# A change to a kernel

A Trainium2 kernel in raw Bass. Each change is traced through the code before it is run; then its result is given, and at the end why.

## The inputs

The reference program's inputs, by name, type and shape:

~~~text
x: float32 [6250, 256]
src: int32 [100000]
dst: int32 [100000]
edge_attr_64: float32 [100000, 64]
L0_gnn_eps: float32 []
L0_gnn_ee_w1: float32 [64, 256]
L0_gnn_ee_b1: float32 [256]
L0_gnn_ee_w2: float32 [256, 256]
L0_gnn_ee_b2: float32 [256]
L0_gnn_w1: float32 [256, 1024]
L0_gnn_b1: float32 [1024]
L0_gnn_g1: float32 [1024]
L0_gnn_be1: float32 [1024]
L0_gnn_w2: float32 [1024, 1024]
L0_gnn_b2: float32 [1024]
L0_gnn_g2: float32 [1024]
L0_gnn_be2: float32 [1024]
L0_gnn_w3: float32 [1024, 256]
L0_gnn_b3: float32 [256]
L0_gnn_bn_g: float32 [256]
L0_gnn_bn_b: float32 [256]
L1_gnn_W: float32 [256, 256]
L1_gnn_b: float32 [256]
L1_gnn_a_src: float32 [1, 8, 32]
L1_gnn_a_trg: float32 [1, 8, 32]
~~~

## The kernel

This version passes the check below. Parts that the changes do not touch are left out, as marked.

~~~python
from contextlib import ExitStack
import concourse.bass as bass
from concourse import mybir
F32, F16, I32, I16 = mybir.dt.float32, mybir.dt.float16, mybir.dt.int32, mybir.dt.int16
BF16 = mybir.dt.bfloat16
ALU = mybir.AluOpType
ACT = mybir.ActivationFunctionType
AX = mybir.AxisListType.X
PE, DVE = mybir.EngineType.PE, mybir.EngineType.DVE
P = 128
N, D, E, ED, H = 6250, 256, 100000, 64, 1024
TN = 125
NT = N // TN
CB = 4
BE = CB * P
RING = 4
NB = -(-E // (BE * RING)) * RING
NBP = NB + RING
NCH = NBP * CB
KH, KD = H // P, D // P
HEADS, HD = 8, 32
TW = D + HEADS
# ... lines 23 to 27 left out
PG = 5
# ... lines 29 to 31 left out
def build(nc, t, out):
    with ExitStack() as ctx:
        keep = Memory(nc, ctx)
        dram = {
            "h0": nc.dram_tensor("h0_scratch", (N, D), F32, kind="Internal").ap(),
# ... lines 37 to 43 stand in the diff
            ("acc", [P, NT, 2 * D], F32),
            ("ident", [P, P], F32), ("iota16", [P, TN], F16),
            ("negbase", [P, NT], F32), ("nodeid", [P, NT], F32),
# ... lines 47 to 64 left out
        maxima, selfmax, ctrg, x1_tail = edges1(nc, t, dram, sb, keep)
        finish(nc, t, dram, sb, maxima, selfmax, ctrg, x1_tail, out)
class Memory:
    def __init__(self, nc, ctx):
        self.nc, self.ctx, self.sems = nc, ctx, []
    def sb(self, name, shape, dt):
        return self.ctx.enter_context(self.nc.sbuf_tensor(name, shape, dt))
    def ps(self, name, shape, dt=F32):
        return self.ctx.enter_context(self.nc.psum_tensor(name, shape, dt))
    def sem(self, name):
        self.sems.append(self.ctx.enter_context(self.nc.semaphore(name)))
        return self.sems[-1]
def prepare(nc, t, dram, sb):
    with ExitStack() as ctx:
# ... lines 79 to 110 left out
        sched_sb = m.sb("sched_sb", [half, 2, 2], I32)
# ... lines 112 to 131 left out
        dve_chain = m.sem("p_dve_chain")
        sched_ready = m.sem("sched_ready")
        stored = m.sem("p_stored")
# ... lines 135 to 143 left out
        def _(sp):
            for i in range(NT // XL):
                sp.dma_start(xall[:, i * XL:(i + 1) * XL, :], x_v[:, i * XL:(i + 1) * XL, :]).then_inc(ld_x[i], 16)
            sp.dma_start(drow[:], t["dst_flat"].rearrange("(p j e) -> p j e", p=half, j=2)).then_inc(ld_dst, 16)
# ... lines 148 to 150 left out
            with sp.Fori(0, NT // PG // 2) as i:
                for u in range(2):
                    tiles = bass.ds((2 * i + u) * PG, PG)
                    sp.wait_ge(h0_ready, 1)
                    sp.sem_inc(h0_ready, -1)
                    sp.dma_start(h0_v[:, tiles, :], h0[:, u]).then_inc(h0_stored[u], 16)
                    sp.wait_ge(tb_ready, 1)
                    sp.sem_inc(tb_ready, -1)
# ... lines 159 to 169 stand in the diff
        @block.gpsimd
        def _(pool):
# ... lines 172 to 177 left out
            for k in range(KD + KH // 2, KD + KH):
                raw = splits[k][0]
                pool.tensor_scalar(raw, raw, WS, wneg[:, k:k + 1], ALU.mult, ALU.add).then_inc(centred, 1)
            pool.memset(acc[:, 0:NT // 2, :], 0.0)
        @block.scalar
        def _(act):
# ... lines 184 to 201 left out
            def high(i, u):
# ... lines 203 to 206 left out
                act.activation(tb[:, u, :, 0:D], xall[:, bass.ds(i * PG, PG), :], ACT.Copy).then_inc(hi_ready, 1)
# ... lines 208 to 243 left out
        def _(dve):
# ... lines 245 to 249 left out
            dve.tensor_copy(sb["iota16"][:], icol[:, 0:TN]).then_inc(dve_chain, 1)
            dve.wait_ge(dve_chain, 1)
            dve.sem_inc(dve_chain, -1)
            dve.tensor_copy(sb["negbase"][:], ineg[:]).then_inc(dve_chain, 1)
# ... lines 254 to 261 left out
            dve.tensor_scalar(sb["ident"][:], idiag[:], 0.0, None, ALU.is_equal).then_inc(dve_chain, 1)
# ... lines 263 to 278 left out
            dve.scalar_tensor_tensor(out=nmr[:], in0=mv[:, :, 0], scalar=-1.0, in1=rstd[:],
                                     op0=ALU.mult, op1=ALU.mult).then_inc(coef_ready, 1)
            dve.wait_ge(ld_small, 96)
            dve.tensor_scalar(sb["epscol"][:], sb["epscol"][:], 2.0, None, ALU.add).then_inc(dve_chain, 1)
# ... lines 283 to 290 left out
            dve.tensor_tensor(sb["ewb"][:], ebr[:], ebh[:], ALU.subtract).then_inc(dve_chain, 1)
# ... lines 292 to 296 left out
            for j in range(2):
                dve.tensor_reduce(ext[:, j:j + 1], drow[:, j, :], AX, ALU.min).then_inc(dve_chain, 1)
                dve.wait_ge(dve_chain, 1)
                dve.sem_inc(dve_chain, -1)
                dve.tensor_reduce(ext[:, 2 + j:3 + j], drow[:, j, :], AX, ALU.max).then_inc(dve_chain, 1)
                dve.wait_ge(dve_chain, 1)
                dve.sem_inc(dve_chain, -1)
            dve.tensor_tensor(cmp_[:], ext[:].unsqueeze(2).broadcast_to([half, 4, NT - 1]),
                              thr[0:half, :].unsqueeze(1).broadcast_to([half, 4, NT - 1]), ALU.is_ge).then_inc(dve_chain, 1)
            dve.wait_ge(dve_chain, 1)
            dve.sem_inc(dve_chain, -1)
# ... lines 308 to 317 stand in the diff
                dve.tensor_tensor(xall[:, bass.ds(i * PG, PG), :], h0[:, u], b2bc[:].unsqueeze(1).broadcast_to([TN, PG, D]),
                                  ALU.add).then_inc(t_ready, 1)
            def low(i, u):
                dve.wait_ge(hi_ready, 1)
                dve.sem_inc(hi_ready, -1)
                dve.tensor_tensor(tb[:, u, :, D:2 * D], xall[:, bass.ds(i * PG, PG), :], tb[:, u, :, 0:D],
                                  ALU.subtract).then_inc(tb_ready, 1)
# ... lines 325 to 342 left out
            dve.tensor_reduce(wsum[:, done:KD + KH], w12[:, done:KD + KH, :], AX, ALU.add).then_inc(dve_chain, 1)
            dve.wait_ge(dve_chain, 1)
            dve.sem_inc(dve_chain, -1)
            dve.tensor_scalar(wneg[:], wsum[:], -WS / H, None, ALU.mult).then_inc(dve_chain, 1)
# ... lines 347 to 349 left out
            for raw, hi, lo in [w3s] + splits:
                dve.wait_ge(whi_ready, 1)
                dve.sem_inc(whi_ready, -1)
                dve.tensor_tensor(lo, raw, hi, ALU.subtract)
    return range(m.sems[0].num, m.sems[-1].num + 1)
def one_hot16(dve, out, iota16, dsts, negbase, b, tile, passed=None):
    for k in range(CB):
        ins = dve.tensor_scalar(out[:, k, :], iota16[:], dsts[:, bass.ds(CB * (b + 1) + k, 1)],
                                negbase[:, bass.ds(tile, 1)], ALU.subtract, ALU.is_equal)
# ... lines 359 to 373 stand in the diff
        acc, iota16, negbase, ewa, ewb = sb["acc"], sb["iota16"], sb["negbase"], sb["ewa"], sb["ewb"]
# ... lines 375 to 381 stand in the diff
        eah = m.sb("eah", [ED + 2, 2, BE], F16)
        rh = m.sb("rh", [P, 2, CB, D], F16)
        rl = m.sb("rl", [P, 2, CB, D], F16)
        hot = m.sb("hot", [P, 3, CB, TN], F16)
        mlp_ps = m.ps("mlp_ps", [P, 2, CB, D])
        sum_ps = m.ps("sum_ps", [TN, 3, 2 * D])
# ... lines 388 to 390 left out
        ld_tab = m.sem("ld_tab")
        cleared = m.sem("cleared")
        idx_ready = [m.sem(f"idx_ready{s}") for s in range(RING)]
        rows_ready = [m.sem(f"rows_ready{s}") for s in range(RING)]
# ... lines 395 to 403 left out
        rows_free = m.sem("rows_free")
        x_chain = m.sem("x_chain")
        hot_ready = m.sem("hot_ready")
        sum_done = m.sem("sum_done")
        sum_free = m.sem("sum_free")
        xhot_ready = m.sem("xhot_ready")
        xsum_done = m.sem("xsum_done")
        chain_sem = m.sem("e_chain")
        block = ctx.enter_context(nc.Block())
# ... lines 413 to 419 stand in the diff
                sp.dma_start(ea[ED:P, s, :], eb).then_inc(ea_ready[s], 16)
            load(0, 0)
            sp.sem_inc(ea_free, 1)
            with sp.Fori(0, NB // RING) as i:
# ... lines 424 to 428 left out
        def _(pool):
            pool.dma_start(dsts[:], t["dst_cols"]).then_inc(ld_dst, 16)
            pool.memset(eah[ED:ED + 2, :, :], 1.0).then_inc(ones_ready, 1)
            with pool.Fori(0, NB // RING):
                for s in range(RING):
                    pool.wait_ge(idx_ready[s], 1)
                    pool.sem_inc(idx_ready[s], -1)
                    for k in range(CB):
# ... lines 437 to 439 left out
                        ).then_inc(rows_ready[s], 16)
        @block.scalar
        def _(act):
# ... lines 443 to 450 left out
            act.activation(zero, iota16[:, 0:1].broadcast_to([P, (NT - NT * 3 // 4) * 2 * D]), ACT.Copy, scale=0.0).then_inc(cleared, 1)
# ... lines 452 to 462 left out
        def _(pe):
# ... lines 464 to 472 left out
            def sums(out, h, ring, s):
                for k in range(CB):
# ... lines 475 to 478 left out
                    ins = pe.matmul(out[:, D:2 * D], lhs, rl[:, s, k, :], start=False, stop=(k == CB - 1), skip_group_check=True)
                return ins
            pe.wait_ge(ld_tab, 16)
            pe.wait_ge(ones_ready, 1)
            pe.sem_inc(ones_ready, -1)
# ... lines 484 to 490 stand in the diff
                    lo, end = tiles[u]
# ... lines 492 to 497 left out
                    pe.wait_ge(rows_ready[u], 16 * CB * (i + 1))
                    sums(sum_ps[:, s, :], s, u, s).then_inc(sum_done, 1)
                    with pe.If(end > lo + 1):
                        with pe.Fori(lo + 1, end):
                            pe.wait_ge(xhot_ready, 1)
                            pe.sem_inc(xhot_ready, -1)
                            sums(sum_ps[:, 2, :], 2, u, s).then_inc(xsum_done, 1)
                    pe.matmul(used_ps[:], ewa[:, 0:1], ewa[:, 0:1], start=True, stop=True).then_inc(r_free, 1)
                    pe.matmul(used_ps[:], ewa[:, 0:1], ewa[:, 0:1], start=True, stop=True).then_inc(rows_free, 1)
        @block.vector
        def _(dve):
            def low_parts(s):
                dve.wait_ge(ea_high, 2)
                dve.sem_inc(ea_high, -2)
                dve.tensor_tensor(eab[ED:P, s, :], ea[ED:P, s, :], eab[ED:P, s, :], ALU.subtract).then_inc(ea_split, 1)
            def add(s, lo):
                dve.wait_ge(chain_sem, 1)
                dve.sem_inc(chain_sem, -1)
                dve.wait_ge(sum_done, 1)
                dve.sem_inc(sum_done, -1)
                a = acc[0:TN, bass.ds(lo, 1), :].rearrange("p a c -> p (a c)")
                dve.tensor_tensor(a, a, sum_ps[:, s, :], ALU.add).then_inc(sum_free, 1)
            def main_hot(b, row, lo):
                one_hot16(dve, hot[:, row], iota16, dsts, negbase, b, lo)
            def extra_hot(b, x):
                one_hot16(dve, hot[:, 2], iota16, dsts, negbase, b, x).then_inc(xhot_ready, 1)
            def add_extra(x):
                dve.wait_ge(xsum_done, 1)
                dve.sem_inc(xsum_done, -1)
                ax = acc[0:TN, bass.ds(x, 1), :].rearrange("p a c -> p (a c)")
                dve.tensor_tensor(ax, ax, sum_ps[:, 2, :], ALU.add).then_inc(x_chain, 1)
                dve.wait_ge(x_chain, 1)
                dve.sem_inc(x_chain, -1)
            def indices(b, s):
                dve.tensor_copy(idx[:, s, :], srcs[:, bass.ds(CB * b, CB)]).then_inc(idx_ready[s], 1)
            def main_hot(b, s, lo):
                one_hot16(dve, hot[:, s], iota16, dsts, negbase, b, lo, chain_sem).then_inc(hot_ready, 1)
            def low_activations(s):
                dve.wait_ge(r_high, 1)
                dve.sem_inc(r_high, -1)
                dve.scalar_tensor_tensor(out=rl[:, s].rearrange("p k d -> p (k d)"), in0=mlp_ps[:, s].rearrange("p k d -> p (k d)"),
                                         scalar=0.0, in1=rh[:, s].rearrange("p k d -> p (k d)"),
                                         op0=ALU.max, op1=ALU.subtract).then_inc(r_split, 1)
            def advance(b, s, ring, lo, end, following):
# ... lines 542 to 552 left out
                with dve.Else():
# ... lines 554 to 556 left out
                    main_hot(b + 1, 1 - s, following)
                dve.wait_ge(rows_free, 1)
                dve.sem_inc(rows_free, -1)
                indices(b - 1 + RING, ring)
            dve.wait_ge(ld_dst, 16)
            dve.wait_ge(ld_tab, 16)
# ... lines 563 to 569 stand in the diff
            dve.memset(acc[:, NT // 2:NT * 3 // 4, :], 0.0).then_inc(chain_sem, 1)
            dve.wait_ge(chain_sem, 1)
            dve.sem_inc(chain_sem, -1)
# ... lines 573 to 579 stand in the diff
                        advance(b, s, u - 1, *tiles[u], tiles[u + 2][0])
                    else:
                        with dve.If(i > 0):
                            advance(b, s, RING - 1, *tiles[u], tiles[u + 2][0])
                        with dve.Else():
# ... lines 585 to 591 stand in the diff
                    extra_hot(NB - 1, x)
                    add_extra(x)
def nodes(nc, t, dram, sb, stale):
    with ExitStack() as ctx:
# ... lines 596 to 644 left out
        def sem(n):
            return m.sem("n_" + n)
# ... lines 647 to 674 left out
        def one(ap, i):
# ... lines 676 to 685 left out
        def has(i, back, ahead=0):
            return not isinstance(i, int) or 0 <= i + ahead - back < NT
        block = ctx.enter_context(nc.Block())
        @block.sync
        def _(sp):
# ... lines 691 to 722 left out
        def _(pool):
# ... lines 724 to 748 left out
        def _(pe):
# ... lines 750 to 855 left out
        def _(act):
# ... lines 857 to 926 left out
        def _(dve):
# ... lines 928 to 1026 left out
            def body(i, p):
                if has(i, 0):
                    dve.wait_ge(hh_ready, 1)
                    dve.sem_inc(hh_ready, -1)
                    dve.scalar_tensor_tensor(out=hl[:], in0=h_ps, scalar=1.0 / WS, in1=hh[:],
                                             op0=ALU.mult, op1=ALU.subtract).then_inc(h_split, 1)
# ... lines 1033 to 1047 left out
                if has(i, 3):
# ... lines 1049 to 1052 left out
                    dve.scalar_tensor_tensor(out=o[:], in0=y_ps[0:TN, 0:D], scalar=1.0 / WS, in1=hx[:, 0, :],
                                             op0=ALU.mult, op1=ALU.add).then_inc(chain_sem, 1)
# ... lines 1055 to 1062 left out
                if has(i, 3):
# ... lines 1064 to 1066 left out
                    dve.tensor_tensor(o[:], o[:], bc["bn_g"][:], ALU.mult).then_inc(chain_sem, 1)
                    dve.wait_ge(chain_sem, 1)
                    dve.sem_inc(chain_sem, -1)
                if has(i, 4):
# ... lines 1071 to 1076 left out
                    dve.tensor_tensor(prow[:], p_ps, baug[:], ALU.add).then_inc(chain_sem, 1)
# ... lines 1078 to 1081 left out
                    dve.tensor_copy(sb["st"][0:TN, bass.ds(i - 4, 1), :].rearrange("p a c -> p (a c)"), prow[:, D:AW]).then_inc(st_kept, 1)
                if has(i, 3):
                    dve.tensor_tensor(o[:], o[:], bc["bn_b"][:], ALU.add).then_inc(chain_sem, 1)
# ... lines 1085 to 1088 left out
                    dve.scalar_tensor_tensor(out=x1[:], in0=o[:], scalar=0.0, in1=hx[:, 1, :],
                                             op0=ALU.max, op1=ALU.add).then_inc(chain_sem, 1)
# ... lines 1091 to 1096 left out
def split3(dve, chain_sem, x, parts, rest):
# ... lines 1098 to 1100 left out
    dve.tensor_tensor(rest, x, parts[0], ALU.subtract).then_inc(chain_sem, 1)
# ... lines 1102 to 1106 left out
    dve.tensor_tensor(parts[2], rest, parts[1], ALU.subtract).then_inc(chain_sem, 1)
    dve.wait_ge(chain_sem, 1)
    dve.sem_inc(chain_sem, -1)
# ... lines 1110 to 1116 stand in the diff
    with ExitStack() as ctx:
        m = Memory(nc, ctx)
        acc, iota16, negbase, nodeid, ident, st = (
# ... lines 1120 to 1128 stand in the diff
        rest = m.sb("rest", [TN, NT, HEADS], F32)
        smax = m.sb("smax", [P, HEADS], F32)
        eself = m.sb("eself", [TN, NT, HEADS], F32)
        pself = m.sb("pself", [TN, NT, HEADS], F32)
        hs = m.sb("hs", [TN, D], F32)
# ... lines 1134 to 1140 stand in the diff
        smax_col = m.sb("smax_col", [HEADS, 1], F32)
# ... lines 1142 to 1151 stand in the diff
        diag_ready, smax_done = m.sem("diag_ready"), m.sem("smax_done")
        trg_ready = m.sem("trg_ready")
        self_in, self_exp = m.sem("self_in"), m.sem("self_exp")
# ... lines 1155 to 1161 stand in the diff
        ht_done, ht_free = m.sem("ht_done"), m.sem("ht_free")
        e_ready, d_ready, p_ready = m.sem("e_ready"), m.sem("d_ready"), m.sem("p_ready")
        feat_ready = m.sem("feat_ready")
        sum_done = m.sem("a_sum_done")
        xhot_ready = m.sem("a_xhot_ready")
        xsum_done = m.sem("a_xsum_done")
        chain_sem = m.sem("a_chain")
        LAST = NB // RING - 1
        def rounds(eng, body):
            for u in range(RING):
                body(0, u)
            with eng.Fori(1, LAST) as i:
                for u in range(RING):
                    body(i, u)
            for u in range(RING):
# ... lines 1177 to 1193 stand in the diff
                sp.dma_start(acc[0:TN, tiles, TW:2 * D], x1_v[:, tiles, 0:fits]).then_inc(ld_x1, 16)
                sp.dma_start(x1_tail[:, tiles, :], x1_v[:, tiles, fits:D]).then_inc(ld_x1, 16)
            def load_self(tile):
                sp.dma_start(hs[:], tab_v[:, bass.ds(tile, 1), 0:D].rearrange("p a c -> p (a c)")).then_inc(hs_ready, 16)
# ... lines 1198 to 1208 stand in the diff
                load_x1(bass.ds(i, 1))
            sp.wait_ge(hs_free, 1)
            sp.sem_inc(hs_free, -1)
            load_self(LAST)
            load_x1(slice(LAST, LAST + 1))
            sp.wait_ge(ld_x1, 32 * (LAST + 2))
        @block.gpsimd
        def _(pool):
            pool.dma_start(dsts[:], t["dst_cols"]).then_inc(ld_dst, 16)
            pool.wait_ge(ld_idx, 16)
            for b in range(NB):
                if b >= RING:
                    pool.wait_ge(rows_free, b - RING + 1)
                for k in range(CB):
                    c = CB * b + k
                    pool.indirect_dma_start(
                        rows[:, b % RING, k, :], None, dram["tab1"],
                        bass.IndirectOffsetOnAxis(ap=srcs[:, c:c + 1], axis=0),
                    ).then_inc(rows_ready[b % RING], 16)
        @block.scalar
# ... lines 1229 to 1236 stand in the diff
                for h in heads:
                    f = slice(h * HD, (h + 1) * HD)
                    ins = act.activation(hs[:, f], hs[:, f], ACT.Copy,
                                         scale=pself[:, bass.ds(tile, 1), h:h + 1].rearrange("p a c -> p (a c)"))
# ... lines 1241 to 1243 left out
                act.wait_ge(hs_ready, 16)
                act.sem_inc(hs_ready, -16)
# ... lines 1246 to 1251 stand in the diff
            scaled(NT - 1, range(HEADS))
# ... lines 1253 to 1258 stand in the diff
                        loaded()
                    scaled(i, range(HEADS)[3 * (u - 1):3 * u])
            rounds(act, body)
        @block.tensor
        def _(pe):
# ... lines 1264 to 1276 left out
            def sums(out, h, row):
                for k in range(CB):
                    ins = pe.matmul(out[:], hot[:, h, k, :], feat[:, row, k, :], start=(k == 0), stop=(k == CB - 1))
                return ins
            def other_sums(row, lo, end):
                with pe.If(end > lo + 1):
                    with pe.Fori(lo + 1, end):
                        pe.wait_ge(xhot_ready, 1)
# ... lines 1285 to 1294 stand in the diff
            pe.wait_ge(smax_in, 1)
            pe.sem_inc(smax_in, -1)
            pe.transpose(sum_ps[0][0:HEADS, 0:TN], part[:], ident[0:TN, 0:TN]).then_inc(smax_turned, 1)
            pe.wait_ge(diag_ready, 1)
            pe.sem_inc(diag_ready, -1)
            pe.matmul(sum_ps[1][:, 0:HEADS], ones[:, 0:TN], diag[:], start=True, stop=True).then_inc(smax_done, 1)
            pe.wait_ge(ld_tab, 16)
# ... lines 1302 to 1333 stand in the diff
                ins.then_inc(chain_sem, 1)
                dve.wait_ge(chain_sem, 1)
                dve.sem_inc(chain_sem, -1)
# ... lines 1337 to 1344 stand in the diff
                    with dve.Fori(lo + 1, end) as x:
# ... lines 1346 to 1384 stand in the diff
                add(2, x)
            settled(dve.tensor_reduce(part[:], st[0:TN, :, 0:HEADS].rearrange("p t h -> p h t"), AX, ALU.max))
# ... lines 1387 to 1392 stand in the diff
            settled(dve.memset(trg[96:KT, 0, :, 0:HEADS], FAR))
            dve.wait_ge(smax_turned, 1)
            dve.sem_inc(smax_turned, -1)
            settled(dve.tensor_reduce(smax_col[:], sum_ps[0][0:HEADS, 0:TN], AX, ALU.max))
# ... lines 1397 to 1403 stand in the diff
            dve.wait_ge(smax_done, 1)
            dve.sem_inc(smax_done, -1)
            settled(dve.tensor_copy(smax[0:TN, :], sum_ps[1][:, 0:HEADS]))
            settled(dve.tensor_tensor(ctrg[:], st[0:TN, :, HEADS:TC], smax[0:TN, :].unsqueeze(1).broadcast_to([TN, NT, HEADS]), ALU.add))
            settled(leaky(dve, ctrg[:], ctrg[:]))
            split3(dve, chain_sem, ctrg[:], [trg[0:TN, q, :, HEADS:TC] for q in range(3)], rest[:])
            dve.sem_inc(trg_ready, 1)
# ... lines 1411 to 1455 stand in the diff
                            add_extra(end - 1)
                            with dve.If(end > lo + 2):
                                with dve.Fori(lo + 1, end - 1) as x:
                                    extra_hot(b - 1, x)
                                    add_extra(x)
                        with dve.Else():
                            usual()
# ... lines 1463 to 1481 stand in the diff
            with dve.If(end > lo + 1):
                with dve.Fori(lo + 1, end) as x:
                    extra_hot(NB - 1, x)
                    add_extra(x)
            add_self(LAST)
    return maxima, selfmax, ctrg, x1_tail
def finish(nc, t, dram, sb, maxima, selfmax, ctrg, x1_tail, out):
    with ExitStack() as ctx:
# ... lines 1490 to 1493 left out
        mx = m.sb("mx", [P, 1], F32)
# ... lines 1495 to 1497 left out
        FB = 5
# ... lines 1499 to 1510 left out
        def _(sp):
            out_v = out.rearrange("(t p) c -> p t c", p=TN)
            for i in range(steps):
                tiles = slice(i * FB, (i + 1) * FB)
                sp.wait_ge(out_ready[i % 2], i // 2 + 1)
                for rows in (slice(0, HALF), slice(HALF, TN)):
                    sp.dma_start(out_v[rows, tiles, :], acc[rows, tiles, 0:D]).then_inc(out_stored, 16)
            sp.wait_ge(out_stored, 32 * steps)
        @block.scalar
        def _(act):
# ... lines 1521 to 1524 left out
        def _(pe):
            pe.wait_ge(mx_ready, 1)
            pe.sem_inc(mx_ready, -1)
            pe.transpose(turn_ps[:], mx[:], ident[:]).then_inc(turned, 1)
# ... lines 1529 to 1532 left out
        def _(pool):
            fits = 2 * D - TW
            for i in range(1, steps, 2):
                tiles = slice(i * FB, (i + 1) * FB)
                a = acc[0:TN, tiles, 0:D]
                pool.wait_ge(normed, (i + 1) // 2)
                pool.tensor_tensor(a[:, :, 0:fits], a[:, :, 0:fits], acc[0:TN, tiles, TW:2 * D], ALU.add)
                pool.tensor_tensor(a[:, :, fits:D], a[:, :, fits:D], x1_tail[:, tiles, :], ALU.add).then_inc(out_ready[1], 1)
        @block.vector
        def _(dve):
            def settled(ins):
                ins.then_inc(chain_sem, 1)
# ... lines 1545 to 1551 stand in the diff
            dve.sem_inc(turned, -1)
            dve.tensor_reduce(mrow[:], turn_ps[:], AX, ALU.max).then_inc(mrow_ready, 1)
            dve.wait_ge(top_done, 1)
            dve.sem_inc(top_done, -1)
            settled(dve.tensor_copy(top[:], top_ps[:]))
# ... lines 1557 to 1564 left out
            for i in range(steps):
                tiles = slice(i * FB, (i + 1) * FB)
                a = acc[0:TN, tiles, 0:D]
                a4 = a.rearrange("p t (h f) -> p t h f", h=HEADS)
                ins = dve.tensor_tensor(a4, a4, g[:, tiles, :].unsqueeze(3).broadcast_to([TN, FB, HEADS, HD]), ALU.mult)
                if i % 2:
                    ins.then_inc(normed, 1)
                else:
                    settled(ins)
                    dve.tensor_tensor(a[:, :, 0:fits], a[:, :, 0:fits], acc[0:TN, tiles, TW:2 * D], ALU.add)
                    dve.tensor_tensor(a[:, :, fits:D], a[:, :, fits:D], x1_tail[:, tiles, :], ALU.add).then_inc(out_ready[0], 1)
# ... lines 1576 to 1605 left out
~~~

## The check

Each version is built for the chip and then run in the instruction-level simulator with its race detector on. The run must end, and the outputs must be finite and agree with the reference within bounds. A version can fail by a data race, a semaphore race, a deadlock, NaN or inf, wrong values, a read of memory that it has not written, or a refusal by the build. The simulator fills memory that was never written with NaN and refuses most reads of bytes that still belong to an earlier tile.

## Change 1, to the kernel above

~~~diff
--- before.py
+++ after.py
@@ -37,7 +37,7 @@
             "tab0": nc.dram_tensor("tab0_scratch", (N, 2 * D), F16, kind="Internal").ap(),
             "tab1": nc.dram_tensor("tab1_scratch", (N, TW), F32, kind="Internal").ap(),
             "x1": nc.dram_tensor("x1_scratch", (N, D), F32, kind="Internal").ap(),
-            "sched": nc.dram_tensor("sched_scratch", (2, NBP + 4), I32, kind="Internal").ap(),
+            "sched": nc.dram_tensor("sched_scratch", (NBP + 4, 2), I32, kind="Internal").ap(),
         }
         sb = {}
         for name, shape, dt in [
@@ -159,11 +159,9 @@
                     sp.dma_start(tb_v[:, tiles, :], tb[:, u]).then_inc(tb_stored[u], 16)
             sp.wait_ge(sched_ready, 1)
             sp.sem_inc(sched_ready, -1)
-            for part in range(2):
-                row = dram["sched"][part]
-                sp.dma_start(row[1:NBP + 1].rearrange("(p j) -> p j", j=2), sched_sb[:, part, :]).then_inc(stored, 16)
-                sp.dma_start(row[0:1].unsqueeze(0), sched_sb[0:1, part, 0:1]).then_inc(stored, 16)
-            sp.wait_ge(stored, 64)
+            sp.dma_start(dram["sched"][1:NBP + 1].rearrange("(p j) c -> p j c", j=2), sched_sb[:]).then_inc(stored, 16)
+            sp.dma_start(dram["sched"][0:1], sched_sb[0:1, 0, :]).then_inc(stored, 16)
+            sp.wait_ge(stored, 32)
             for u in range(2):
                 sp.wait_ge(h0_stored[u], 16)
                 sp.wait_ge(tb_stored[u], 16)
@@ -308,10 +306,10 @@
             dve.tensor_reduce(tile[:], cmp_[:], AX, ALU.add).then_inc(dve_chain, 1)
             dve.wait_ge(dve_chain, 1)
             dve.sem_inc(dve_chain, -1)
-            dve.tensor_copy(sched_sb[:, 0, :], tile[:, 0:2]).then_inc(dve_chain, 1)
+            dve.tensor_copy(sched_sb[:, :, 0], tile[:, 0:2]).then_inc(dve_chain, 1)
             dve.wait_ge(dve_chain, 1)
             dve.sem_inc(dve_chain, -1)
-            dve.tensor_scalar(sched_sb[:, 1, :], tile[:, 2:4], 1.0, None, ALU.add).then_inc(sched_ready, 1)
+            dve.tensor_scalar(sched_sb[:, :, 1], tile[:, 2:4], 1.0, None, ALU.add).then_inc(sched_ready, 1)
             def summed(i, u):
                 dve.wait_ge(norm_ready, 1)
                 dve.sem_inc(norm_ready, -1)
@@ -359,15 +357,13 @@
         if passed is not None and k == 0:
             ins.then_inc(passed, 1)
     return ins
-def tiles_of(nc, engine, table, b, n):
+def spans_of(nc, engine, table, b, n):
     why = "the schedule counts the tile bounds that a dst has passed: 0 to NT - 1, and one more for ends"
-    both = []
-    for part, least in ((0, 0), (1, 1)):
-        _, v = nc.values_load_multi_w_load_instructions(
-            table[0:1, part, bass.ds(b + 1, n)], engines=[engine], min_val=least, max_val=NT - 1 + part,
-            skip_runtime_bounds_check_because=why)
-        both.append(v)
-    return list(zip(*both))
+    _, v = nc.values_load_multi_w_load_instructions(
+        table[0:1, bass.ds(b + 1, n), :].rearrange("a n c -> a (n c)"), engines=[engine], min_val=0, max_val=NT,
+        skip_runtime_bounds_check_because=why)
+    return [(nc.s_assert_within(v[2 * j], 0, NT - 1, skip_runtime_bounds_check_because=why),
+             nc.s_assert_within(v[2 * j + 1], 1, NT, skip_runtime_bounds_check_because=why)) for j in range(n)]
 def edges0(nc, t, dram, sb):
     with ExitStack() as ctx:
         m = Memory(nc, ctx)
@@ -375,7 +371,7 @@
         srcs = m.sb("srcs", [P, NCH], I32)
         dsts = m.sb("dsts", [P, NCH + CB], F32)
         idx = m.sb("idx", [P, RING, CB], I32)
-        table = m.sb("table0", [1, 2, NBP + 4], I32)
+        table = m.sb("table0", [1, NBP + 4, 2], I32)
         rows = m.sb("rows", [P, RING, CB, 2 * D], F16)
         ea = m.sb("ea", [P, 2, BE], F32)
         eab = m.sb("eab", [P, 2, BE], F16)
@@ -413,7 +409,7 @@
         @block.sync
         def _(sp):
             sp.dma_start(srcs[:], t["src_cols"]).then_inc(ld_idx, 16)
-            sp.dma_start(table[:, :, 0:NBP + 1], dram["sched"][:, 0:NBP + 1].unsqueeze(0)).then_inc(ld_tab, 16)
+            sp.dma_start(table[:, 0:NBP + 1, :], dram["sched"][0:NBP + 1, :].unsqueeze(0)).then_inc(ld_tab, 16)
             def load(b, s):
                 eb = t["edge_t"][bass.ds(b, 1)].rearrange("a d e -> (a d) e")
                 sp.dma_start(ea[0:ED, s, :], eb).then_inc(ea_ready[s], 16)
@@ -484,7 +480,7 @@
             pe.sem_inc(sum_free, 2)
             edge_mlp(0)
             with pe.Fori(0, NB // RING) as i:
-                tiles = tiles_of(nc, PE, table, RING * i, RING)
+                tiles = spans_of(nc, PE, table, RING * i, RING)
                 for u in range(RING):
                     b, s = RING * i + u, u % 2
                     edge_mlp(1 - s)
@@ -563,7 +559,7 @@
             dve.wait_ge(ld_idx, 16)
             for b in range(RING):
                 indices(b, b)
-            main_hot(0, 0, tiles_of(nc, DVE, table, 0, 1)[0][0])
+            main_hot(0, 0, spans_of(nc, DVE, table, 0, 1)[0][0])
             dve.wait_ge(chain_sem, 1)
             dve.sem_inc(chain_sem, -1)
             low_parts(0)
@@ -573,7 +569,7 @@
             dve.wait_ge(cleared, 1)
             dve.sem_inc(cleared, -1)
             with dve.Fori(0, NB // RING) as i:
-                tiles = tiles_of(nc, DVE, table, RING * i - 1, RING + 2)
+                tiles = spans_of(nc, DVE, table, RING * i - 1, RING + 2)
                 for u in range(RING):
                     b, s = RING * i + u, u % 2
                     if u:
@@ -585,7 +581,7 @@
                             low_parts(1 - s)
                             low_activations(s)
                             main_hot(b + 1, 1 - s, tiles[u + 2][0])
-            lo, end = tiles_of(nc, DVE, table, NB - 1, 1)[0]
+            lo, end = spans_of(nc, DVE, table, NB - 1, 1)[0]
             add((NB - 1) % 2, lo)
             with dve.If(end > lo + 1):
                 with dve.Fori(lo + 1, end) as x:
@@ -1110,7 +1106,7 @@
 def leaky(dve, out, x):
     return dve.scalar_tensor_tensor(out=out, in0=x, scalar=SLOPE, in1=x, op0=ALU.mult, op1=ALU.max)
 def edges1(nc, t, dram, sb, keep):
-    maxima = keep.sb("maxima", [P, CB, HEADS], F32)
+    maxima = keep.sb("maxima", [P, RING, CB, HEADS], F32)
     selfmax = keep.sb("selfmax", [TN, 1], F32)
     ctrg = keep.sb("ctrg", [TN, NT, HEADS], F32)
     x1_tail = keep.sb("x1_tail", [TN, NT, D - (2 * D - TW)], F32)
@@ -1120,9 +1116,10 @@
             sb["acc"], sb["iota16"], sb["negbase"], sb["nodeid"], sb["ident"], sb["st"])
         KT = TN + 1
         TC = 2 * HEADS
+        PAIR = RING // 2
         srcs = m.sb("a_srcs", [P, NCH], I32)
         dsts = m.sb("a_dsts", [P, NCH + CB], F32)
-        table = m.sb("table1", [1, 2, NBP + 4], I32)
+        table = m.sb("table1", [1, NBP + 4, 2], I32)
         dstb = m.sb("dstb", [P, RING, BE], I32)
         nid = m.sb("nid", [P, NT], F32)
         trg = m.sb("trg", [P, 3, NT, TC], BF16)
@@ -1134,7 +1131,7 @@
         rows = m.sb("a_rows", [P, RING, CB, TW], F32)
         hot_t = m.sb("hot_t", [P, RING + 1, BE], BF16)
         hot = m.sb("a_hot", [P, RING + 1, CB, TN], F32)
-        e = m.sb("e", [P, 2, CB, HEADS], F32)
+        e = m.sb("e", [P, RING, CB, HEADS], F32)
         d = m.sb("d", [P, 2, CB, HEADS], F32)
         feat = m.sb("feat", [P, RING, CB, TW], F32)
         part = m.sb("part", [TN, HEADS], F32)
@@ -1142,10 +1139,12 @@
         diag = m.sb("diag", [HEADS, HEADS], F32)
         ones = m.sb("a_ones", [HEADS, P], F32)
         tiny = m.sb("a_tiny", [1, 1], F32)
+        spare = m.sb("a_spare", [1, 1], F32)
         ht_ps = [m.ps(f"ht{s}_ps", [P, CB, TC]) for s in range(2)]
         used_ps = m.ps("a_used_ps", [1, 1])
         sum_ps = [m.ps(f"sum{s}_ps", [TN, TW]) for s in range(3)]
         p_ps = m.ps("p_ps", [P, CB, HEADS])
+        iota_ps = m.ps("iota_ps", [P, TN])
         ld_idx, ld_dst, ld_tab = m.sem("a_ld_idx"), m.sem("a_ld_dst"), m.sem("a_ld_tab")
         ld_x1 = m.sem("ld_x1")
         smax_in, smax_turned = m.sem("smax_in"), m.sem("smax_turned")
@@ -1155,7 +1154,7 @@
         hs_ready, hs_scaled, hs_free = m.sem("hs_ready"), m.sem("hs_scaled"), m.sem("hs_free")
         rows_ready = [m.sem(f"a_rows_ready{s}") for s in range(RING)]
         rows_free = m.sem("a_rows_free")
-        dstb_ready = [m.sem(f"dstb_ready{s}") for s in range(RING)]
+        dstb_ready = [m.sem(f"dstb_ready{h}") for h in range(2)]
         dstb_free = m.sem("dstb_free")
         hot_t_ready = m.sem("hot_t_ready")
         xhot_t_ready, xhot_t_free = m.sem("xhot_t_ready"), m.sem("xhot_t_free")
@@ -1177,17 +1176,25 @@
                 body(LAST, u)
         def has(i, u, ahead):
             return not isinstance(i, int) or 0 <= RING * i + u + ahead < NB
+        def await_(eng, sem, i, u, k=0, n=1):
+            if isinstance(i, int):
+                eng.wait_ge(sem, 1)
+                eng.sem_inc(sem, -1)
+            else:
+                eng.wait_ge(sem, n * u + k + 1)
+                if (u, k) == (RING - 1, n - 1):
+                    eng.sem_inc(sem, -n * RING)
         block = ctx.enter_context(nc.Block())
         @block.sync
         def _(sp):
             sp.dma_start(srcs[:], t["src_cols"]).then_inc(ld_idx, 16)
-            dst_rows = t["dst_flat"].rearrange("(b e) -> b e", e=BE)
-            def load(b, s):
-                sp.dma_start(dstb[:, s, :], dst_rows[bass.ds(b, 1)].broadcast_to([P, BE])).then_inc(dstb_ready[s], 16)
+            dst_rows = t["dst_flat"].rearrange("(b r e) -> b (r e)", r=PAIR, e=BE)
+            def load(pair, h):
+                sp.dma_start(dstb[:, h * PAIR:(h + 1) * PAIR, :].rearrange("p r e -> p (r e)"),
+                             dst_rows[bass.ds(pair, 1)].broadcast_to([P, PAIR * BE])).then_inc(dstb_ready[h], 16)
             load(0, 0)
-            sp.dma_start(table[:, :, 0:NBP + 1], dram["sched"][:, 0:NBP + 1].unsqueeze(0)).then_inc(ld_tab, 16)
-            for s in range(1, RING):
-                load(s, s)
+            sp.dma_start(table[:, 0:NBP + 1, :], dram["sched"][0:NBP + 1, :].unsqueeze(0)).then_inc(ld_tab, 16)
+            load(1, 1)
             x1_v, fits = dram["x1"].rearrange("(t p) c -> p t c", p=TN), 2 * D - TW
             tab_v = dram["tab1"].rearrange("(t p) c -> p t c", p=TN)
             def load_x1(tiles):
@@ -1198,11 +1205,11 @@
             load_self(NT - 1)
             load_x1(slice(LAST + 1, NT))
             with sp.Fori(0, LAST) as i:
-                for u in range(RING):
+                for h in range(2):
                     sp.wait_ge(dstb_free, 1)
                     sp.sem_inc(dstb_free, -1)
-                    load(RING * (i + 1) + u, u)
-                    if u == 0:
+                    load(2 * (i + 1) + h, h)
+                    if h == 0:
                         sp.wait_ge(hs_free, 1)
                         sp.sem_inc(hs_free, -1)
                         load_self(i)
@@ -1229,8 +1236,6 @@
         def _(act):
             act.activation(tiny[:], sb["lneps"][0:1, :], ACT.Exp)
             def exponents(s, row):
-                act.wait_ge(d_ready, 1)
-                act.sem_inc(d_ready, -1)
                 act.activation(feat[:, row, :, D:TW], d[:, s], ACT.Exp)
                 act.activation(p_ps[:], d[:, s], ACT.Exp).then_inc(p_ready, 1)
             def scaled(tile, heads):
@@ -1246,6 +1251,8 @@
             act.wait_ge(self_in, 1)
             act.sem_inc(self_in, -1)
             act.activation(pself[:], eself[:], ACT.Exp).then_inc(self_exp, 1)
+            act.wait_ge(d_ready, 1)
+            act.sem_inc(d_ready, -1)
             exponents(0, 0)
             act.wait_ge(self_exp, 1)
             loaded()
@@ -1253,6 +1260,7 @@
             def body(i, u):
                 s = u % 2
                 if has(i, u, 1):
+                    await_(act, d_ready, i, u)
                     exponents(1 - s, (u + 1) % RING)
                 if u:
                     if u == 1:
@@ -1285,10 +1293,6 @@
                         pe.sem_inc(xhot_ready, -1)
                         sums(sum_ps[2], RING, row).then_inc(xsum_done, 1)
             def prepared(s, row, lo, end):
-                pe.wait_ge(hot_t_ready, 1)
-                pe.sem_inc(hot_t_ready, -1)
-                pe.wait_ge(ht_free, 1)
-                pe.sem_inc(ht_free, -1)
                 targets(ht_ps[s], row, lo, True)
                 other_targets(ht_ps[s], lo, end)
                 pe.matmul(used_ps[:], ident[:, 0:1], ident[:, 0:1], start=True, stop=True).then_inc(ht_done, 1)
@@ -1302,32 +1306,36 @@
             pe.wait_ge(trg_ready, 1)
             pe.sem_inc(trg_ready, -1)
             pe.sem_inc(ht_free, 2)
-            early = tiles_of(nc, PE, table, 0, 3)
+            early = spans_of(nc, PE, table, 0, 3)
             for b in range(3):
+                pe.wait_ge(hot_t_ready, 1)
+                pe.sem_inc(hot_t_ready, -1)
+                pe.wait_ge(ht_free, 1)
+                pe.sem_inc(ht_free, -1)
                 prepared(b % 2, b, *early[b])
-            def body_of(tiles):
+            def body_of(spans):
                 def body(i, u):
                     s = u % 2
                     if has(i, u, -1):
-                        other_sums((u - 1) % RING, *tiles[u])
-                    pe.wait_ge(feat_ready, 1)
-                    pe.sem_inc(feat_ready, -1)
-                    pe.sem_inc(rows_free, 1)
+                        other_sums((u - 1) % RING, *spans[u])
+                    await_(pe, feat_ready, i, u)
                     sums(sum_ps[s], u, u).then_inc(sum_done, 1)
                     if has(i, u, 3):
-                        prepared(1 - s, (u + 3) % RING, *tiles[u + 4])
+                        await_(pe, hot_t_ready, i, u)
+                        await_(pe, ht_free, i, u)
+                        prepared(1 - s, (u + 3) % RING, *spans[u + 4])
                 return body
-            one = tiles_of(nc, PE, table, -1, RING + 4)
+            one = spans_of(nc, PE, table, -1, RING + 4)
             for u in range(RING):
                 body_of(one)(0, u)
             with pe.Fori(1, LAST) as i:
-                tiles = tiles_of(nc, PE, table, RING * i - 1, RING + 4)
+                spans = spans_of(nc, PE, table, RING * i - 1, RING + 4)
                 for u in range(RING):
-                    body_of(tiles)(i, u)
-            one = tiles_of(nc, PE, table, RING * LAST - 1, RING + 4)
+                    body_of(spans)(i, u)
+            one = spans_of(nc, PE, table, RING * LAST - 1, RING + 4)
             for u in range(RING):
                 body_of(one)(LAST, u)
-            other_sums((NB - 1) % RING, *tiles_of(nc, PE, table, NB - 1, 1)[0])
+            other_sums((NB - 1) % RING, *spans_of(nc, PE, table, NB - 1, 1)[0])
         @block.vector
         def _(dve):
             def settled(ins):
@@ -1337,8 +1345,9 @@
             def node_hot(slot, row, tile):
                 return dve.tensor_scalar(hot_t[0:KT, slot, :], dstb[0:KT, row, :], nid[0:KT, bass.ds(tile, 1)], None, ALU.is_equal)
             def first_hot(row, lo):
-                dve.wait_ge(dstb_ready[row], 16)
-                dve.sem_inc(dstb_ready[row], -16)
+                if row % PAIR == 0:
+                    dve.wait_ge(dstb_ready[row // PAIR], 16)
+                    dve.sem_inc(dstb_ready[row // PAIR], -16)
                 node_hot(row, row, lo).then_inc(hot_t_ready, 1)
             def other_hots(row, lo, end):
                 with dve.If(end > lo + 1):
@@ -1346,39 +1355,29 @@
                         dve.wait_ge(xhot_t_free, 1)
                         dve.sem_inc(xhot_t_free, -1)
                         node_hot(RING, row, x).then_inc(xhot_t_ready, 1)
-            def summed(u, s, turns):
-                dve.wait_ge(rows_ready[u], 16 * CB * turns)
-                dve.wait_ge(ht_done, 1)
-                dve.sem_inc(ht_done, -1)
-                dve.tensor_tensor(e[:, s], rows[:, u, :, D:TW], ht_ps[s][:, :, 0:HEADS], ALU.add).then_inc(e_ready, 1)
-            def bent(s):
-                dve.wait_ge(e_ready, 1)
-                dve.sem_inc(e_ready, -1)
-                leaky(dve, e[:, s], e[:, s]).then_inc(e_ready, 1)
-            def shifted(s):
-                dve.wait_ge(e_ready, 1)
-                dve.sem_inc(e_ready, -1)
-                dve.tensor_tensor(d[:, s], e[:, s], ht_ps[s][:, :, HEADS:TC], ALU.subtract).then_inc(d_ready, 1)
-                dve.tensor_tensor(maxima[:], maxima[:], e[:, s], ALU.max).then_inc(ht_free, 1)
+            def summed(u, s):
+                return dve.tensor_tensor(e[:, u], rows[:, u, :, D:TW], ht_ps[s][:, :, 0:HEADS], ALU.add)
+            def shifted(u, s):
+                return dve.tensor_tensor(d[:, s], e[:, u], ht_ps[s][:, :, HEADS:TC], ALU.subtract)
             def weighted(u):
-                dve.wait_ge(p_ready, 1)
-                dve.sem_inc(p_ready, -1)
                 p = p_ps[:].unsqueeze(3).broadcast_to([P, CB, HEADS, HD])
-                dve.tensor_tensor(feat[:, u, :, 0:D].rearrange("p k (h f) -> p k h f", h=HEADS),
-                                  rows[:, u, :, 0:D].rearrange("p k (h f) -> p k h f", h=HEADS), p, ALU.mult).then_inc(feat_ready, 1)
+                return dve.tensor_tensor(feat[:, u, :, 0:D].rearrange("p k (h f) -> p k h f", h=HEADS),
+                                         rows[:, u, :, 0:D].rearrange("p k (h f) -> p k h f", h=HEADS), p, ALU.mult)
             def add(slot, tile):
                 a = acc[0:TN, bass.ds(tile, 1), 0:TW].rearrange("p a c -> p (a c)")
-                settled(dve.tensor_tensor(a, a, sum_ps[slot][:], ALU.add))
+                return dve.tensor_tensor(a, a, sum_ps[slot][:], ALU.add)
             def add_self(tile):
                 dve.wait_ge(hs_scaled, 1)
                 dve.sem_inc(hs_scaled, -1)
                 a = acc[0:TN, bass.ds(tile, 1), 0:D].rearrange("p a c -> p (a c)")
-                settled(dve.tensor_tensor(a, a, hs[:], ALU.add))
-                dve.sem_inc(hs_free, 1)
-            def main_hot(b, row, lo):
-                one_hot16(dve, hot[:, row], iota16, dsts, negbase, b, lo)
+                dve.tensor_tensor(a, a, hs[:], ALU.add).then_inc(hs_free, 1)
+            def edge_hot(slot, b, tile):
+                at = dsts[:, bass.ds(CB * (b + 1), CB)].unsqueeze(2).broadcast_to([P, CB, TN])
+                return dve.scalar_tensor_tensor(out=hot[:, slot], in0=at, scalar=negbase[:, bass.ds(tile, 1)],
+                                                in1=iota_ps[:].unsqueeze(1).broadcast_to([P, CB, TN]),
+                                                op0=ALU.add, op1=ALU.is_equal)
             def extra_hot(b, x):
-                one_hot16(dve, hot[:, RING], iota16, dsts, negbase, b, x).then_inc(xhot_ready, 1)
+                edge_hot(RING, b, x).then_inc(xhot_ready, 1)
             def add_extra(x):
                 dve.wait_ge(xsum_done, 1)
                 dve.sem_inc(xsum_done, -1)
@@ -1387,6 +1386,7 @@
             dve.sem_inc(smax_in, 1)
             dve.memset(ones[:], 1.0)
             dve.memset(maxima[:], FAR)
+            dve.tensor_copy(iota_ps[:], iota16[:])
             dve.memset(nid[96:KT, :], float(N))
             settled(dve.memset(trg[0:KT], 0.0))
             dve.tensor_copy(nid[0:TN, :], nodeid[0:TN, :])
@@ -1397,7 +1397,7 @@
             settled(dve.tensor_scalar(diag[:], ident[0:HEADS, 0:HEADS], smax_col[:], None, ALU.mult))
             dve.sem_inc(diag_ready, 1)
             dve.wait_ge(ld_tab, 16)
-            early = tiles_of(nc, DVE, table, 0, 3)
+            early = spans_of(nc, DVE, table, 0, 3)
             first_hot(0, early[0][0])
             first_hot(1, early[1][0])
             split3(dve, chain_sem, st[0:TN, :, HEADS:TC], [trg[0:TN, q, :, 0:HEADS] for q in range(3)], rest[:])
@@ -1411,45 +1411,54 @@
             dve.sem_inc(xhot_t_free, 1)
             other_hots(0, *early[0])
             other_hots(1, *early[1])
+            dve.sem_inc(dstb_free, 1)
             settled(dve.tensor_tensor(eself[:], st[0:TN, :, 0:HEADS], st[0:TN, :, HEADS:TC], ALU.add))
             settled(leaky(dve, eself[:], eself[:]))
             dve.tensor_reduce(selfmax[:], eself[:].rearrange("p t h -> p (t h)"), AX, ALU.max)
             settled(dve.tensor_tensor(eself[:], eself[:], ctrg[:], ALU.subtract))
             dve.sem_inc(self_in, 1)
             dve.wait_ge(ld_dst, 16)
-            summed(0, 0, 1)
-            bent(0)
-            main_hot(0, 0, early[0][0])
-            shifted(0)
+            dve.wait_ge(rows_ready[0], 16 * CB)
+            dve.wait_ge(ht_done, 1)
+            dve.sem_inc(ht_done, -1)
+            settled(summed(0, 0))
+            settled(leaky(dve, e[:, 0], e[:, 0]))
+            shifted(0, 0).then_inc(d_ready, 1)
+            edge_hot(0, 0, early[0][0]).then_inc(ht_free, 1)
             first_hot(2, early[2][0])
             other_hots(2, *early[2])
             dve.wait_ge(self_exp, 1)
             settled(dve.tensor_copy(acc[0:TN, :, D:TW], pself[:]))
-            dve.sem_inc(dstb_free, 3)
-            def body_of(tiles):
+            def body_of(spans):
                 def body(i, u):
-                    b, s = RING * i + u, u % 2
+                    b, s, following = RING * i + u, u % 2, (u + 1) % RING
                     def usual():
-                        if has(i, u, 1):
-                            summed((u + 1) % RING, 1 - s, i + (u + 1) // RING + 1)
-                        weighted(u)
-                        if has(i, u, 1):
-                            bent(1 - s)
-                            main_hot(b + 1, (u + 1) % RING, tiles[u + 2][0])
-                        if has(i, u, -1):
-                            dve.sem_inc(dstb_free, 1)
-                        if has(i, u, 3):
-                            first_hot((u + 3) % RING, tiles[u + 4][0])
-                        if has(i, u, 1):
-                            shifted(1 - s)
                         if u == 0:
                             add_self(i - 1 if not isinstance(i, int) or i else NT - 1)
+                        if has(i, u, 1):
+                            dve.wait_ge(rows_ready[following], 16 * CB * (i + (u + 1) // RING + 1))
+                            await_(dve, ht_done, i, u)
+                            summed(following, 1 - s).then_inc(e_ready, 1)
+                        await_(dve, p_ready, i, u)
+                        weighted(u).then_inc(feat_ready, 1)
+                        if has(i, u, 1):
+                            await_(dve, e_ready, i, u, 0, 2)
+                            leaky(dve, e[:, following], e[:, following]).then_inc(e_ready, 1)
+                        if has(i, u, 3):
+                            first_hot((u + 3) % RING, spans[u + 4][0])
+                        if has(i, u, 1):
+                            await_(dve, e_ready, i, u, 1, 2)
+                            shifted(following, 1 - s).then_inc(d_ready, 1)
+                            edge_hot(following, b + 1, spans[u + 2][0]).then_inc(rows_free, 1)
+                        if u == 2:
+                            dve.tensor_tensor(maxima[:], maxima[:], e[:], ALU.max)
                         if has(i, u, -1):
-                            dve.wait_ge(sum_done, 1)
-                            dve.sem_inc(sum_done, -1)
-                            add(1 - s, tiles[u][0])
+                            await_(dve, sum_done, i, u)
+                            add(1 - s, spans[u][0]).then_inc(ht_free, 1)
+                        else:
+                            dve.memset(spare[:], 0.0).then_inc(ht_free, 1)
                     if has(i, u, -1):
-                        lo, end = tiles[u]
+                        lo, end = spans[u]
                         with dve.If(end > lo + 1):
                             extra_hot(b - 1, end - 1)
                             usual()
@@ -1463,19 +1472,21 @@
                     else:
                         usual()
                     if has(i, u, 3):
-                        other_hots((u + 3) % RING, *tiles[u + 4])
+                        other_hots((u + 3) % RING, *spans[u + 4])
+                        if u % PAIR == 0 and has(i, u, 3 + RING):
+                            dve.sem_inc(dstb_free, 1)
                 return body
-            one = tiles_of(nc, DVE, table, -1, RING + 4)
+            one = spans_of(nc, DVE, table, -1, RING + 4)
             for u in range(RING):
                 body_of(one)(0, u)
             with dve.Fori(1, LAST) as i:
-                tiles = tiles_of(nc, DVE, table, RING * i - 1, RING + 4)
+                spans = spans_of(nc, DVE, table, RING * i - 1, RING + 4)
                 for u in range(RING):
-                    body_of(tiles)(i, u)
-            one = tiles_of(nc, DVE, table, RING * LAST - 1, RING + 4)
+                    body_of(spans)(i, u)
+            one = spans_of(nc, DVE, table, RING * LAST - 1, RING + 4)
             for u in range(RING):
                 body_of(one)(LAST, u)
-            lo, end = tiles_of(nc, DVE, table, NB - 1, 1)[0]
+            lo, end = spans_of(nc, DVE, table, NB - 1, 1)[0]
             dve.wait_ge(sum_done, 1)
             dve.sem_inc(sum_done, -1)
             add((NB - 1) % 2, lo)
@@ -1545,7 +1556,7 @@
                 dve.wait_ge(chain_sem, 1)
                 dve.sem_inc(chain_sem, -1)
             settled(dve.memset(ones[:], 1.0))
-            settled(dve.tensor_reduce(mx[:], maxima[:].rearrange("p k h -> p (k h)"), AX, ALU.max))
+            settled(dve.tensor_reduce(mx[:], maxima[:].rearrange("p r k h -> p (r k h)"), AX, ALU.max))
             settled(dve.tensor_tensor(mx[0:TN, :], mx[0:TN, :], selfmax[:], ALU.max))
             dve.sem_inc(mx_ready, 1)
             dve.wait_ge(turned, 1)
~~~

### Trace

**Step 1. The hunks.**
- Schedule: `sched` becomes (NBP+4, 2); two DMAs replace four, and `stored` is awaited at 32. `tile` feeds stride-2 columns of `sched_sb`.
- `spans_of` replaces `tiles_of`, with one interleaved load. `table0` and `table1` become [1, NBP+4, 2].
- `maxima` and `e` get RING slots. `spare` (SBUF) and `iota_ps` (PSUM) are new.
- `dstb_ready` shrinks to two semaphores; loads move pairs of rows.
- `await_` counts upward within a loop trip and subtracts `n * RING` at its end.
- Waits move out of `exponents` and `prepared`. `rows_free` moves from PE to DVE, and `ht_free` to `add`.
- `add` and `add_self` lose `settled`. `add_self` moves to the head of `usual`.
- `edge_hot` replaces `one_hot16` in `edges1`.
- `dstb_free` is raised by `dve.sem_inc` after `other_hots`.
- `finish` reduces the larger `maxima`.

**Step 2. Schedule layout.** NB = ceil(100000/2048)*4 = 196, NBP = 200, LAST = 48. `sched_sb` is [half, 2, 2], with j then column. Column 0 receives `tile[:, 0:2]` and column 1 receives ends, so `dram["sched"][1:NBP + 1]` viewed as "p j c" matches, given half = 100. Two DMAs of 16 give 32. `spans_of` reads pairs (2j, 2j+1), so start and end keep their order. Rows 0..200 are loaded; the deepest read is `RING * LAST - 1 + 1 + 7` = 199. Closed.

**Step 3. Counting waits.** With n = 1 the loop waits for 1, 2, 3, 4 and then subtracts 4. A producer one ahead leaves 5 - 4 = 1 for the next trip, which is the right credit. For `e_ready`, n = 2: the waits are 1 to 8, then minus 8; `summed` and the leaky step each add one per body. Credits on `ht_free`: 2 at the start and 1 from `edge_hot(0, ...)` serve the three early batches, then each body adds one (the `spare` memset in body 0) for `prepared` of b+3. The three early `ht_done` serve summing of batches 0, 1 and 2. Nothing is short.

**Step 4. Ring frees.** Pool waits for `b - RING + 1` on `rows_free`; body b raises it on `edge_hot`, issued after `weighted(u)`. At b = 195 the need is 192 and bodies 0..194 supply 195. For `dstb_free`, SP takes 2*48 = 96. Supply is 1 early plus even b with b + 7 < 196, which is b = 0..188, or 95 more: 96. No deadlock arises from the counts.

**Step 5. New operands.** `edge_hot` has `dsts` in SBUF, a pointer scalar `negbase`, and `iota_ps` in PSUM: one PSUM tensor input, as the Trainium skill allows. dst + negbase == iota equals the old comparison. `iota_ps` is written in fp32 before the first `settled`. Printed PSUM tensors number 2 + 1 + 3 + 1 + 1 = 8, which is 8 banks at one each. `e[:]` at u = 2 holds batches 4i..4i+3, all bent, since `await_(dve, e_ready, i, u, 1, 2)` precedes.

**Step 6. Does a wait order each read-modify-write of `acc`?** Removed with `settled` are a wait on `chain_sem` after each `add` and each `add_self`. In ordinary bodies, `summed(...).then_inc(e_ready, 1)` follows the previous body's add and is awaited before the next add, so a later DVE completion stands between them. That closes add to add inside the steady loop.

Now u = 3 followed by u = 0. Body (0, 3) ends with `add(1 - s, spans[3][0])`, which is batch 2: edges 1024..1535. With about 2000 edges per tile this is normally tile 0. Body (1, 0) starts `usual` with `add_self(0)`, whose operand is `acc[0:TN, tile 0, 0:D]`. It waits only on `hs_scaled`, which ACT raises from body (0, 3). ACT there waited for `d_ready`, raised by `shifted` before that add. At most an `extra_hot` sits between the two. No semaphore that DVE awaits here says that the add has landed.

**Step 7. Is an order on the same engine enough?** The Trainium skill states, in its section on the DVE drain, that the drain does not make a same-engine read-after-write safe, and that the tail of a tile just written can be read stale unless a semaphore or an intervening op separates them. The kernel's own chains agree: in `edges0`, `add` waits on `chain_sem`, which the first instruction of the preceding `main_hot` raises.

**Step 8. The end of the loop.** In body (48, 3), `has(i, u, 1)` is false, so there is no `e_ready` wait. That body ends in `add` for batch 194. Then comes `dve.wait_ge(sum_done, 1)` and `add((NB - 1) % 2, lo)` for batch 195. PE raises that `sum_done` after `feat_ready` from `weighted(3)`, which was issued before the batch-194 add. Edges 99328..99999 lie in tile 49, which begins near 98000. Two consecutive additions to `acc` tile 49 are therefore unordered. Only register loads and that wait lie between. The same holds for batches 193 and 194: the `p_ready` and `sum_done` waits of body (48, 3) rest on DVE work issued before the batch-193 add.

**Step 9. The `dstb_free` increment.** In body (i, 0), `first_hot(3, ...)` reads `dstb` row 3. Then come `shifted`, `edge_hot`, `add`, possibly `other_hots`, and a bare `dve.sem_inc(dstb_free, 1)`. The awaited `e_ready` was raised by the leaky step before `first_hot`, and `sum_done` hangs on earlier work. The skill's PSUM page warns that a sequencer increment waits only for dispatch of earlier instructions. So SP may issue `load(2 * (i + 1) + h, h)` over pair 1 with its last reader not known to be done. If `other_hots` runs, its `node_hot` reads the row directly before the increment. The deleted version raised it after the next batch's `bent`, whose `e_ready` wait covered that read.

**Step 10. Other buffers.** `p_ps` is overwritten only after `shifted`, which follows `weighted`. `sum_ps[s]` is rewritten after `feat_ready`, which follows the add of two batches earlier. The first RING slots of `hot` and the `feat` slots are four batches deep and covered by `sum_done`; the extra slot of `hot` is covered by `xsum_done`. These hold.

**Step 11. Forecast.** The counts balance, layouts agree and operands are legal. What fails is ordering. The bare `dstb_free` increment is met from body (0, 0) on; `add` against `add_self` on tile 0 follows at the first loop trip; the two adds to tile 49 do not depend on close data. All are accesses to the same SBUF bytes that no semaphore orders, so a data race is the expected report.

Verdict before the run: it fails with a data race (chance of passing: 13 in 100).

### Result

The version failed with a data race.

~~~text
RaceCondition: Single-core race (core 0)
WRITE(dstb) without proper synchronization with prior op READ(dstb) which is DVE instruction #3384, but this WRITE is only synchronized with DVE instructions through #3379. The current op is SDMA packets on HWDGE queue of SP (qSPDynamicHW) engines 0,1,2,3,4,5,6,7,8,9,10,11,12,13,14,15 (#692 on engine 0).
Prior Instruction I-10994 : DVE TensorScalarPtr out=[dt.bfloat16@hot_t_set+2048:[[2560, 126], [1, 512]]] in=[dt.int32@dstb_set+1536:[[2048, 126], [1, 512]], dt.float32@nid_set:R[DVE_tmp_10997][[50, 126], [1, 1]]] op0=AluOpType.is_equal reverse0=False op1=AluOpType.bypass reverse1=False apply_transpose=False is_tensor_scalar_addr=False is_scalar_tensor_tensor=False is_tensor_tensor_scan=False negate_second_output=False  update:S[xhot_t_ready]++1
Current Instruction I-6615 :  SP DMACopy out=[dt.int32@dstb_set+1024:[[2048, 128], [1, 1024]], R64[SP_bcreg0_lo:SP_bcreg0_hi]] in=[dt.int32@dst_flat_set:R[SP_tmp_6613][[0, 128], [1, 1024]], R64[SP_bcreg0_lo:SP_bcreg0_hi]] queue=qSPDynamicHW mode=Copy oob_is_err=True cce_op=AluOpType.bypass single_packet=False ant_dge_precooked=True  update:S[dstb_ready1]+=16
~~~

## Trying a fix

Step 9 found it: DVE #3384 is the `node_hot` of `other_hots` on `dstb` row 3 (+1536, into `hot_t` slot 4); the SP write at +1024 covers rows 2 and 3. The last awaited DVE work, #3379, fits the leaky step five instructions earlier. Steps 6 and 8 name the same slip in `acc`.

~~~diff
--- before.py
+++ after.py
@@ -1382,5 +1382,5 @@
                 dve.wait_ge(xsum_done, 1)
                 dve.sem_inc(xsum_done, -1)
-                add(2, x)
+                settled(add(2, x))
             settled(dve.tensor_reduce(part[:], st[0:TN, :, 0:HEADS].rearrange("p t h -> p h t"), AX, ALU.max))
             dve.sem_inc(smax_in, 1)
@@ -1412,6 +1412,6 @@
             other_hots(0, *early[0])
             other_hots(1, *early[1])
+            settled(dve.tensor_tensor(eself[:], st[0:TN, :, 0:HEADS], st[0:TN, :, HEADS:TC], ALU.add))
             dve.sem_inc(dstb_free, 1)
-            settled(dve.tensor_tensor(eself[:], st[0:TN, :, 0:HEADS], st[0:TN, :, HEADS:TC], ALU.add))
             settled(leaky(dve, eself[:], eself[:]))
             dve.tensor_reduce(selfmax[:], eself[:].rearrange("p t h -> p (t h)"), AX, ALU.max)
@@ -1434,6 +1434,4 @@
                     b, s, following = RING * i + u, u % 2, (u + 1) % RING
                     def usual():
-                        if u == 0:
-                            add_self(i - 1 if not isinstance(i, int) or i else NT - 1)
                         if has(i, u, 1):
                             dve.wait_ge(rows_ready[following], 16 * CB * (i + (u + 1) // RING + 1))
@@ -1444,4 +1442,8 @@
                         if has(i, u, 1):
                             await_(dve, e_ready, i, u, 0, 2)
+                            if u == 0:
+                                add_self(i - 1 if not isinstance(i, int) or i else NT - 1)
+                            if u % PAIR == 1 and has(i, u, 2 + RING):
+                                dve.sem_inc(dstb_free, 1)
                             leaky(dve, e[:, following], e[:, following]).then_inc(e_ready, 1)
                         if has(i, u, 3):
@@ -1455,5 +1457,9 @@
                         if has(i, u, -1):
                             await_(dve, sum_done, i, u)
-                            add(1 - s, spans[u][0]).then_inc(ht_free, 1)
+                            ins = add(1 - s, spans[u][0])
+                            if has(i, u, 3):
+                                ins.then_inc(ht_free, 1)
+                            else:
+                                settled(ins)
                         else:
                             dve.memset(spare[:], 0.0).then_inc(ht_free, 1)
@@ -1474,6 +1480,4 @@
                     if has(i, u, 3):
                         other_hots((u + 3) % RING, *spans[u + 4])
-                        if u % PAIR == 0 and has(i, u, 3 + RING):
-                            dve.sem_inc(dstb_free, 1)
                 return body
             one = spans_of(nc, DVE, table, -1, RING + 4)
@@ -1490,5 +1494,5 @@
             dve.wait_ge(sum_done, 1)
             dve.sem_inc(sum_done, -1)
-            add((NB - 1) % 2, lo)
+            settled(add((NB - 1) % 2, lo))
             with dve.If(end > lo + 1):
                 with dve.Fori(lo + 1, end) as x:
@@ -1496,4 +1500,5 @@
                     add_extra(x)
             add_self(LAST)
+            settled(dve.memset(spare[:], 0.0))
     return maxima, selfmax, ctrg, x1_tail
 def finish(nc, t, dram, sb, maxima, selfmax, ctrg, x1_tail, out):
~~~

Each pair is now freed in the next body, after the wait for `summed`, which DVE issues behind `other_hots`; the early credit follows a settled operation. `add_self` sits between the two `e_ready` waits, and the last adds are settled. The credits keep their number, and SP needs them only bodies later. Left over is the risk of an order the first race hid, such as `summed` rewriting an `e` row that `maxima` has just read, or the counting waits. Chance of passing: 72 in 100.

The patched version failed with a data race.

~~~text
RaceCondition: Single-core race (core 0)
WRITE(e) without proper synchronization with prior op READ(e) which is DVE instruction #3398, but this WRITE is only synchronized with DVE instructions through #3394.
Prior Instruction I-11250 : DVE TensorTensor out=[dt.float32@maxima_set:[[128, 128], [1, 128]]] in=[dt.float32@maxima_set:[[128, 128], [1, 128]], dt.float32@e_set:[[128, 128], [1, 128]]] op=AluOpType.max 
Current Instruction I-11371 : DVE TensorTensor out=[dt.float32@e_set:[[128, 128], [1, 32]]] in=[dt.float32@a_rows_set+256:[[4224, 128], [264, 4], [1, 8]], dt.float32@ht0_ps_set:[[64, 128], [16, 4], [1, 8]]] op=AluOpType.add  update:S[e_ready]++1
~~~

### A second try, on top of the first

The `dstb` race is gone; the first try had left a hazard that the race hid. DVE #3398 is the `maxima` operation of body (0, 2), which reads all four rows of `e`. Body (0, 3) has `following` 0, so its `summed` writes row 0, the 32 elements at offset 0. The last wait before it is the second `e_ready` wait, for the leaky step: #3394, with `first_hot`, `shifted` and `edge_hot` before #3398. The waits for `sum_done`, `rows_ready` and `ht_done` between them rest on older DVE work. The change set it off by gathering the maxima once a trip over all of `e`. The repair must supply a completed `maxima` before the next `summed`. Moving the line elsewhere behind the second `e_ready` wait would not do, because each next body rewrites one row, so it is settled in place.

~~~diff
--- before.py
+++ after.py
@@ -1454,5 +1454,5 @@
                             edge_hot(following, b + 1, spans[u + 2][0]).then_inc(rows_free, 1)
                         if u == 2:
-                            dve.tensor_tensor(maxima[:], maxima[:], e[:], ALU.max)
+                            settled(dve.tensor_tensor(maxima[:], maxima[:], e[:], ALU.max))
                         if has(i, u, -1):
                             await_(dve, sum_done, i, u)
~~~

`settled` raises and takes `chain_sem` on DVE alone, so no count shifts and no deadlock can follow, and `summed` of body (i, 3) is then ordered behind the read. The other rewritten buffers, recounted, have a wait between: `acc` through `e_ready` or `settled`, the first RING slots of `hot_t` through `ht_done` and its extra slot through `xhot_t_free`, `d` through `p_ready`. What remains is a reuse in left-out lines or an order in the counting waits. Chance of passing: 77 in 100.

The patched version passed the check.

The second message is gone, so `settled` orders the `maxima` read; no run tested the `acc` hunks alone, nor was the patched version run on a chip. The faults are cured with more order than needed: `add(2, x)` now waits after every extra tile, and `add` after `maxima`. The second cause is wrong that "The last wait before it is the second `e_ready` wait": `sum_done` and others follow. Of them all it reaches the latest DVE instruction, #3394. In the first try, "SP needs them only bodies later" is wrong too: SP can take a credit at once, and it is DVE's `first_hot` that needs the reloaded pair two bodies later.

## Why change 1 failed

The deciding rule is from the PSUM page of the Trainium skill: a sequencer increment waits only for the dispatch of earlier engine instructions. Before change 1, `dstb_free` was raised after the next batch's `bent`, whose `e_ready` wait covered the readers.

The second fault follows another rule, which the race detector applies here: a DVE read must be known complete before a later DVE write to the same bytes. Before the change, `e` had two slots and `maxima` read one; the next batch wrote the other, and its `e_ready` waits came before the slot was reused.

By the skill page's rule a chip has the same hazard on `dstb`: the load could overwrite it under its last reader. Not run on a chip.

The trace in hindsight. The forecast of a data race was right. Step 9 decided it: `node_hot` "reads the row directly before the increment".

Step 4 is false: "b = 0..188, or 95 more: 96". In the `Fori`, `has` is true for a non-int i, so b = 190 raises too: 96 more, 97 against 96 taken. The spare credit does no harm, and the patched version keeps that number.

Step 6 is false: "At most an `extra_hot` sits between". `add_extra` and `other_hots` may also run there.

Step 5 is false in one detail: `iota_ps` is not written "before the first `settled`". The settled `tensor_reduce` into `part` stands before it, and the copy falls between that one and the settled `memset` of `trg`.

The definition of half in step 2 is not printed, but the old DMAs of NBP = 200 entries, two per partition of `sched_sb`, imply 100.

The `acc` races of steps 6 and 8 are in neither message; the first try mended them before a run could show them. Step 9 does not name the early `dstb_free` increment, which was bare as well, right behind `other_hots(1, *early[1])`; the first try put a settled operation before it. Step 10 did not test `maxima` reading `e[:]` before `summed` rewrites `e[:, 0]`, and the second run stopped there.

To carry over. When a change moves a bare `sem_inc` that frees a buffer for a DMA, find the completion waits before it on that engine and check that together they cover every reader, including those in conditional helpers such as `other_hots`. When a change widens a read from one slot to the whole ring, check it against the next write to any slot.
